# A change to a kernel

A Trainium2 kernel in raw Bass. Each change is traced through the code before it is run; then its result is given, and at the end why.

## The inputs

The reference program's inputs, by name, type and shape:

~~~text
x: float32 [8, 512, 256]
ctx_1024: float32 [8, 1024, 256]
mask_1x1xSxS2_bk1: bool [1, 1, 512, 1024]
L0_xattn_w_q: float32 [256, 1024]
L0_xattn_w_k: float32 [256, 1024]
L0_xattn_w_v: float32 [256, 1024]
L0_xattn_w_o: float32 [1024, 256]
L0_ffn_kernel: float32 [256, 256]
L0_ffn_bias: float32 [256]
L0_ffn_a: float32 [256, 16]
L0_ffn_b: float32 [16, 256]
~~~

## The kernel

This version passes the check below. Parts that the changes do not touch are left out, as marked.

~~~python
import concourse.bass as bass
from concourse import mybir
from contextlib import ExitStack
fp32 = mybir.dt.float32
fp16 = mybir.dt.float16
i32 = mybir.dt.int32
u8 = mybir.dt.uint8
ALU = mybir.AluOpType
ACT = mybir.ActivationFunctionType
AX = mybir.AxisListType
P = 128
EPS = 1e-5
# ... lines 13 to 19 left out
WS = 64.0
def xattn_ffn(nc, x, ctx_in, mask, w_q, w_k, w_v, w_o, kern, bias, lora_a, lora_b, out):
    B, S, D = x.shape
    K = ctx_in.shape[1]
    HD = w_q.shape[1]
    DH = 64
    H = HD // DH
    R = lora_a.shape[1]
    ST, KT, DT, HT = S // P, K // P, D // P, HD // P
    NG = H // GROUP
    PV_BEHIND, HALF_BUFS, TURN_BUFS = 3, 3, 4
# ... lines 31 to 40 left out
    with es:
        def sb(name, shape, dt=fp32):
            return es.enter_context(nc.sbuf_tensor(name, shape, dt))
        def sem(name):
            return es.enter_context(nc.semaphore(name))
        ident = sb("ident", [P, P])
# ... lines 47 to 56 left out
        bias_all = sb("bias_all", [P, D])
# ... lines 58 to 64 left out
        arena = sb("arena", [P, ARENA // 4])
# ... lines 66 to 68 left out
            def take(self, shape, dt=fp32):
                n = 1
                for s in shape:
                    n *= s
                words = n if dt in (fp32, i32) else n // 2
                a = arena[:, self.at:self.at + words]
                self.at += words
                assert self.at * 4 <= ARENA, self.at * 4
                if dt != fp32:
                    a = a.bitcast(dt)
                names = [f"a{i}" for i in range(len(shape))]
                if len(shape) == 1:
                    return a
                return a.rearrange(f"p ({' '.join(names)}) -> p {' '.join(names)}",
                                   **{m: s for m, s in zip(names[1:], shape[1:])})
# ... lines 84 to 89 left out
        g_x = g.take([ST, D])
        g_c = g.take([KT, D])
        g_xn = g.take([ST, D])
# ... lines 93 to 100 left out
        g_o = g.take([HD])
# ... lines 102 to 109 left out
        g_x1 = g.take([D])
        g_x1b = g.take([D])
        g_x2 = g.take([D])
        g_x2T = g.take([DT, P])
        g_y = g.take([2, D])
# ... lines 115 to 121 stand in the diff
        f_ffn_lo = f.take([DT, D], fp16)
        c_in = [f.take([2, D]) for _ in range(2)]
        x_in = f.take([ST, D])
        xn = f.take([ST, D])
        xT_hi = f.take([DT, S], fp16)
        xT_lo = f.take([DT, S], fp16)
        cT_hi = f.take([DT, 2, WINDOW], fp16)
        cT_lo = f.take([DT, 2, WINDOW], fp16)
        f_k = [f.take([2, HT, WINDOW], fp16) for _ in range(2)]
        v_hi = [f.take([H, DH + 1], fp16) for _ in range(2)]
        v_lo = [f.take([H, DH + 1], fp16) for _ in range(2)]
        vr = [f.take([H, DH + 1], fp16) for _ in range(2)]
        an = Layout()
        an.at = f.at
# ... lines 136 to 142 left out
        probs = [f.take([GROUP, WINDOW]) for _ in range(2)]
        p_half = [f.take([3, GROUP, P], fp16) for _ in range(HALF_BUFS)]
# ... lines 145 to 150 stand in the diff
        x1 = f.take([D])
        x1b = [f.take([D]) for _ in range(2)]
        x2 = f.take([D])
        x2T_hi = f.take([DT, P], fp16)
        x2T_lo = f.take([DT, P], fp16)
        spare = mask_u8.rearrange("p t k -> p (t k)").bitcast(fp32).rearrange("p (i d) -> p i d", d=D)
# ... lines 157 to 171 left out
        ps_a = es.enter_context(nc.psum_tensor("ps_a", [P, 2, 1024], fp32))
        gp_s = ps_a
        ps_b = [es.enter_context(nc.psum_tensor(f"ps_b{i}", [P, 512], fp32)) for i in range(4)]
# ... lines 175 to 179 left out
        p_lora, p_bias = ps_b[0], ps_a[:, 1, 512:1024]
        p_item = ps_b[1:4]
# ... lines 182 to 194 left out
        ffn_max_all = sem("ffn_max_all")
        aT_made = sem("aT_made")
# ... lines 197 to 202 stand in the diff
        g_ones = sem("g_ones")
        gx_loaded = sem("gx_loaded")
# ... lines 205 to 229 left out
        split_hi = sem("split_hi")
        split_lo = [sem(f"split_lo{i}") for i in range(4)]
        scaled = sem("scaled")
        ffn_split = sem("ffn_split")
        ffn_steps = sem("ffn_steps")
# ... lines 235 to 241 left out
        xn_made = sem("xn_made")
        item_made = sem("item_made")
        item_hi = sem("item_hi")
        item_done = sem("item_done")
# ... lines 246 to 273 left out
        for t in range(KT):
            for c in range(HD // 512):
# ... lines 276 to 280 left out
        def item_evacuation(eng, kind, i, j, src, copy, scale_copy):
# ... lines 282 to 291 left out
        NS = ST * NG
        NT = B * ST
        LAST = B * NS
        SLOTS = LAST + 3 * NG
        LANES = 3
        PROJ = [["c", "x0"], ["x1"], ["k0"], ["k1", "k2"],
                ["k3", "q0"], [], ["q1"], ["q2"],
                ["q3", "q4"], [], ["q5"], ["q6"],
# ... lines 300 to 306 stand in the diff
            late = [(name, k // NG - back) for name, back in LATE[k % NG] if 0 <= k // NG - back < NT]
            return proj, late
        items_at, hi_at = [len(ALL_PROJ)], [len(ALL_PROJ)]
        for k in range(SLOTS):
            proj, late = slot_items(k)
            assert len(proj) + len(late) <= LANES
            items_at.append(items_at[k] + len(proj) + len(late))
            hi_at.append(hi_at[k] + len(proj) + sum(name in SPLIT for name, _ in late))
        class Slot:
            def __init__(self, k):
                self.k = k
                self.u, self.batch, self.par = k % NS, k // NS, k // NS % 2
                self.t, self.g = self.u // NG, self.u % NG
                self.proj, self.late = slot_items(k)
                self.norm_ahead = k < LAST - 2 * NS
            def before(self):
                return Slot(self.k - 1)
            def bank(self, i):
                return (items_at[self.k] + i) % LANES
            def item(self, i, more=0):
                return items_at[self.k] + i + more
            def hi_item(self, i, more=0):
                return hi_at[self.k] + i + more
        class Start:
            k, batch, par, proj = -1, -1, 1, ALL_PROJ
            def item(self, i, more=0):
                return i + more
# ... lines 334 to 360 stand in the diff
            sp.dma_start(x_in, x_v[1]).then_inc(x_loaded, 16)
# ... lines 362 to 368 left out
            def slot(s):
                if s.k < LAST:
                    turn_probs(s.k)
                if s.u == 1 and s.norm_ahead:
                    sp.wait_ge(xn_made, ST * (s.batch + 2))
                    sp.dma_start(x_in, x_v[s.batch + 2]).then_inc(x_loaded, 16)
# ... lines 375 to 383 left out
            for k in range(SLOTS):
                slot(Slot(k))
            for i in range(2):
                sp.wait_ge(out_stored[i], 16 * (NT // 2 + 1))
        def fast_pool(pool):
# ... lines 389 to 394 left out
            def norm(n):
# ... lines 396 to 398 left out
                nc.gpsimd.tensor_tensor(ln_shift, ln_minus, ln_rstd, ALU.mult).then_inc(ln_rstd_made, 1)
            def rest_parts(i):
                return p_half[i][:, 2].rearrange("p e (c k) -> p e c k", c=P // REST)
            def split_probs(k):
# ... lines 403 to 413 left out
                nc.gpsimd.tensor_tensor(lo_main, main, hi_main, ALU.subtract)
                pool.wait_ge(p_hi_made, 2 * k + 2)
                nc.gpsimd.tensor_tensor(rests[:, :, 2, :], rest, rests[:, :, 0, :], ALU.subtract).then_inc(p_lo_made, 1)
# ... lines 417 to 423 stand in the diff
            def slot(s):
# ... lines 425 to 427 left out
                if s.g == 2 and 0 <= tile < NT:
                    pool.wait_ge(t_var_made, tile + 1)
                    nc.gpsimd.tensor_tensor(t_rstd, t_var, neg_half[:, 0:1], ALU.pow).then_inc(t_pow_made, 1)
                    pool.wait_ge(t_pow_made, tile + 1)
# ... lines 432 to 438 stand in the diff
            for k in range(SLOTS):
                slot(Slot(k))
        def fast_act(act):
            def item(s, i, name):
                par = 1 - s.par
                kind, j = name[0], int(name[1:] or 0)
                act.wait_ge(item_made, s.item(i, 1))
                bank = p_item[s.bank(i)]
                if kind == "c":
                    src = bank[:, :].rearrange("p (d t k) -> p d t k", d=DT, t=2)
                    nc.scalar.activation(cT_hi[:, :, :, 0:P], src, ACT.Copy)
                    ins = nc.scalar.activation(cT_hi[:, :, 0, P:WINDOW], src[:, :, 1, 0:REST], ACT.Copy)
                elif kind == "x":
                    ins = nc.scalar.activation(xT_hi[:, j, :], bank[:, :], ACT.Copy)
                elif kind == "k":
                    a, z = K_TILES * j, K_TILES * (j + 1)
                    ins = nc.scalar.activation(
                        f_k[par][:, 0, a:z, :],
                        bank[:, 0:(z - a) * WINDOW].rearrange("p (m k) -> p m k", m=z - a), ACT.Copy)
                elif kind == "v":
                    n = H // 2
                    ins = nc.scalar.activation(v_hi[par][:, n * j:n * (j + 1), 0:DH],
                                               bank[:, :].rearrange("p (h d) -> p h d", h=n), ACT.Copy,
                                               scale=span[:, KEEP:KEEP + 1])
                elif kind == "r":
                    n = H // 2
                    ins = nc.scalar.activation(vr[par][:, n * j:n * (j + 1), 0:DH],
                                               bank[:, :].rearrange("p (h d) -> p h d", h=n), ACT.Copy,
                                               scale=span[:, REST_KEEP:REST_KEEP + 1])
                else:
                    ins = nc.scalar.activation(f_q[par][:, 0, j, :], bank[:, :], ACT.Copy)
                ins.then_inc(item_hi, 1)
            def exps(k):
                act.wait_ge(max_made, k + 1)
                if k >= 2:
                    act.wait_ge(p_lo_made, k - 1)
                for h in range(GROUP):
                    ins = nc.scalar.activation(probs[k % 2][:, h, :],
                                               p_scores[k % 2][:, h % 2, h // 2 * WINDOW:(h // 2 + 1) * WINDOW],
                                               ACT.Exp, bias=neg_max[k % 2][:, h:h + 1], scale=F_EXP)
                ins.then_inc(exp_made, 1)
            def norm_apply(t, n):
                act.wait_ge(ln_rstd_made, n)
                nc.scalar.activation(xn[:, t, :], x_in[:, t, :], ACT.Identity, bias=ln_shift[:, t:t + 1],
                                     scale=ln_rstd[:, t:t + 1]).then_inc(xn_made, 1)
            def tail_item(s, i, name):
                act.wait_ge(item_made, s.item(i, 1))
                bank = p_item[s.bank(i)]
                if name == "n":
                    ins = nc.scalar.activation(x2T_hi.rearrange("p t q -> p (t q)"), bank[:, 0:D], ACT.Copy)
                else:
                    m = slice(HT // 2 * int(name[1]), HT // 2 * (int(name[1]) + 1))
                    ins = nc.scalar.activation(oT_hi[:, m, :].rearrange("p t q -> p (t q)"), bank[:, :], ACT.Copy)
# ... lines 492 to 504 stand in the diff
                for name, tile in s.late:
                    if name == "n":
                        act.wait_ge(t_rstd_made, tile + 1)
                        nc.scalar.activation(x2, x1, ACT.Identity, bias=t_shift[:, :], scale=t_rstd[:, :]) \
                            .then_inc(x2_made, 1)
                if s.k < LAST - 1:
                    exps(s.k + 1)
                for i, name in enumerate(s.proj):
                    item(s, i, name)
                for i, (name, _) in enumerate(s.late):
                    if name in SPLIT:
                        tail_item(s, len(s.proj) + i, name)
                if s.norm_ahead and s.u >= NS - ST:
                    norm_apply(s.u - (NS - ST), s.batch + 3)
            for k in range(SLOTS):
                slot(Slot(k))
        def fast_dve(dve):
            links = [0]
            def link(ins):
                links[0] += 1
                ins.then_inc(f_chain, 1)
                dve.wait_ge(f_chain, links[0])
# ... lines 527 to 541 left out
            def item(s, i, name):
                par = 1 - s.par
                kind, j = name[0], int(name[1:] or 0)
                dve.wait_ge(item_hi, s.hi_item(i, 1))
# ... lines 546 to 553 left out
                elif kind == "k":
                    a, z = K_TILES * j, K_TILES * (j + 1)
                    ins = nc.vector.tensor_tensor(
                        f_k[par][:, 1, a:z, :],
                        bank[:, 0:(z - a) * WINDOW].rearrange("p (m k) -> p m k", m=z - a),
                        f_k[par][:, 0, a:z, :], ALU.subtract)
                elif kind == "v":
                    n = H // 2
                    ins = nc.vector.scalar_tensor_tensor(
                        out=v_lo[par][:, n * j:n * (j + 1), 0:DH], in0=bank[:, :].rearrange("p (h d) -> p h d", h=n),
                        scalar=span[:, KEEP:KEEP + 1], in1=v_hi[par][:, n * j:n * (j + 1), 0:DH], op0=ALU.mult,
                        op1=ALU.subtract)
                elif kind == "r":
                    n, low = H // 2, slice(REST, 2 * REST)
                    ins = nc.vector.scalar_tensor_tensor(
                        out=vr[par][low, n * j:n * (j + 1), 0:DH],
                        in0=bank[low, :].rearrange("p (h d) -> p h d", h=n), scalar=span[low, REST_KEEP:REST_KEEP + 1],
                        in1=vr[par][low, n * j:n * (j + 1), 0:DH], op0=ALU.mult, op1=ALU.subtract)
                else:
                    ins = nc.vector.tensor_tensor(f_q[par][:, 1, j, :], bank[:, :], f_q[par][:, 0, j, :],
                                                  ALU.subtract)
                ins.then_inc(item_done, 1)
            def maxima(k):
                dve.wait_ge(scored, k + 1)
                link(nc.vector.tensor_reduce(
                    p_max[k % 2].rearrange("p (i e) -> p e i", e=2),
# ... lines 580 to 603 stand in the diff
                bank = p_item[s.bank(i)]
                if name in SPLIT:
                    split_before = sum(other in SPLIT for other, _ in s.late[:i - len(s.proj)])
                    dve.wait_ge(item_hi, s.hi_item(len(s.proj) + split_before, 1))
                else:
                    dve.wait_ge(item_made, s.item(i, 1))
                if name[0] == "o":
                    m = slice(HT // 2 * int(name[1]), HT // 2 * (int(name[1]) + 1))
                    nc.vector.tensor_tensor(oT_lo[:, m, :].rearrange("p t q -> p (t q)"), bank[:, :],
                                            oT_hi[:, m, :].rearrange("p t q -> p (t q)"), ALU.subtract) \
                        .then_inc(item_done, 1)
                elif name == "n":
                    nc.vector.tensor_tensor(x2T_lo.rearrange("p t q -> p (t q)"), bank[:, 0:D],
                                            x2T_hi.rearrange("p t q -> p (t q)"), ALU.subtract).then_inc(item_done, 1)
                elif name == "w":
# ... lines 619 to 621 left out
                    nc.vector.scalar_tensor_tensor(out=x1, in0=bank[:, 0:D], scalar=1.0 / (WS * WS),
                                                   in1=x_res[:, tile % 2], op0=ALU.mult, op1=ALU.add) \
                        .then_inc(item_done, 1)
                    dve.wait_ge(item_done, s.item(i, 1))
                    link(nc.vector.bn_stats(t_stats, x1))
                    nc.vector.memset(wait_slot[:, :], 0.0)
                    link(nc.vector.bn_aggr(t_mv, t_stats))
                    nc.vector.tensor_scalar(t_minus, t_mv[:, 0:1], -1.0, None, ALU.mult)
                    nc.vector.tensor_scalar(t_var, t_mv[:, 1:2], EPS, None, ALU.add).then_inc(t_var_made, 1)
                else:
                    dve.wait_ge(x1b_made, tile + 1)
                    dve.wait_ge(out_stored[tile % 2], 16 * (tile // 2 + 1))
                    nc.vector.tensor_tensor(y[:, tile % 2], bank[:, 0:D], x1b[tile % 2], ALU.add).then_inc(out_made, 1)
                    dve.wait_ge(out_made, tile + 1)
                    dve.sem_inc(item_done, 1)
            def slot(s):
# ... lines 638 to 666 left out
        def fast_pe(pe):
            def wt(i, half):
                return (w_hi, w_lo)[half][i].rearrange("p (t n) -> p t n", t=HT if i == 3 else DT)
            def halves(dst, terms, first=True, last=True):
                n = 3 * len(terms)
                for j, (a_hi, a_lo, b_hi, b_lo) in enumerate(terms):
                    for i, (a, c) in enumerate(((a_hi, b_hi), (a_hi, b_lo), (a_lo, b_hi))):
                        at = 3 * j + i
                        mm = nc.tensor.matmul(dst, a, c, start=(first and at == 0), stop=(last and at == n - 1))
                return mm
            def claim(s, i):
                if s.k >= 0 or i >= LANES:
                    pe.wait_ge(item_done, s.item(i, 1 - LANES))
                return p_item[s.bank(i)]
            def item(s, i, name):
                kind, j = name[0], int(name[1:] or 0)
                bank = claim(s, i)
                if kind == "c":
                    b = s.batch + 1
                    pe.wait_ge(gathered[b % 2], 32 * (b // 2 + 1))
                    for d in range(DT):
                        for part in range(2):
                            mm = nc.tensor.transpose(bank[:, (2 * d + part) * P:(2 * d + part + 1) * P],
                                                     c_in[b % 2][:, part, d * P:(d + 1) * P], ident[:, :])
                elif kind == "x":
                    pe.wait_ge(xn_made, ST * (s.batch + 2))
                    for t in range(ST):
                        mm = nc.tensor.transpose(bank[:, t * P:(t + 1) * P], xn[:, t, j * P:(j + 1) * P], ident[:, :])
                elif kind == "k":
                    a, z = K_TILES * j, K_TILES * (j + 1)
                    for m in range(a, z):
                        cols = slice(m * P, (m + 1) * P)
                        mm = halves(bank[:, (m - a) * WINDOW:(m - a + 1) * WINDOW],
                                    [(wt(1, 0)[:, d, cols], wt(1, 1)[:, d, cols], cT_hi[:, d, 0, :],
                                      cT_lo[:, d, 0, :]) for d in range(DT)])
                elif kind == "q":
                    cols = slice(j * P, (j + 1) * P)
                    mm = halves(bank[:, :], [(wt(0, 0)[:, d, cols], wt(0, 1)[:, d, cols], xT_hi[:, d, :],
                                              xT_lo[:, d, :]) for d in range(DT)])
                else:
                    part = 0 if kind == "v" else 1
                    cols = slice(j * 512, (j + 1) * 512)
                    mm = halves(bank[:, :], [(cT_hi[:, d, part, 0:P], cT_lo[:, d, part, 0:P], wt(2, 0)[:, d, cols],
                                              wt(2, 1)[:, d, cols]) for d in range(DT)])
                mm.then_inc(item_made, 1)
# ... lines 712 to 718 stand in the diff
                par, t, grp = k // NS % 2, k % NS // NG, k % NG
                if t == 0:
                    pe.wait_ge(item_done, queries_done(k // NS, grp))
                if k >= 2:
                    pe.wait_ge(exp_made, k - 1)
                for i in range(2):
                    m = 2 * grp + i
                    for q_half, k_half in ((0, 0), (0, 1), (1, 0)):
                        for e in range(2):
                            own = slice(e * DH, (e + 1) * DH)
                            mm = nc.tensor.matmul(p_scores[k % 2][:, e, i * WINDOW:(i + 1) * WINDOW],
                                                  f_q[par][own, q_half, m, t * P:(t + 1) * P],
                                                  f_k[par][own, k_half, m, :],
                                                  start=(q_half + k_half == 0), stop=(q_half == 1))
                mm.then_inc(scored, 1)
            def weighted_values(k):
                par, grp = k // NS % 2, k % NG
# ... lines 736 to 738 left out
                turn, cols = pT[k % TURN_BUFS], DH + 1
                for e in range(GROUP):
                    h, dst = grp * GROUP + e, p_out[:, e * cols:(e + 1) * cols]
                    halves(dst, [(turn[:, 0, e, :], turn[:, 1, e, :], v_hi[par][:, h, :], v_lo[par][:, h, :])],
                           last=False)
                    mm = nc.tensor.matmul(dst, turn[:, 2, e, :], vr[par][:, h, :], start=False, stop=True)
# ... lines 745 to 760 stand in the diff
                    pe.wait_ge(attn_made, NG * tile + (2 if name == "o0" else 4))
                    for m in range(HT // 2):
                        c = int(name[1]) * HT // 2 + m
# ... lines 764 to 769 stand in the diff
                elif name == "n":
                    pe.wait_ge(x2_made, tile + 1)
# ... lines 772 to 777 stand in the diff
                mm.then_inc(item_made, 1)
            def slot(s):
                if s.k < LAST - 2:
                    scores(s.k + 2)
                if 0 <= s.k - PV_BEHIND < LAST:
                    weighted_values(s.k - PV_BEHIND)
                for i, name in enumerate(s.proj):
                    item(s, i, name)
                for i, (name, tile) in enumerate(s.late):
                    tail_item(s, len(s.proj) + i, name, tile)
            for k in range(SLOTS):
                slot(Slot(k))
# ... lines 790 to 798 stand in the diff
            after_setup(sp)
# ... lines 800 to 807 left out
                    sp.dma_start(out_v[b, t], g_y[:, t % 2, :]).then_inc(y_stored[t % 2], 16)
# ... lines 809 to 815 stand in the diff
                pool.wait_ge(g_var, b * (ST + 1) + 1)
                nc.gpsimd.tensor_tensor(rstd[:, :], var_eps[:, :], neg_half[:, :], ALU.pow).then_inc(g_rstd, 1)
                for t in range(ST):
# ... lines 819 to 822 left out
                    nc.gpsimd.tensor_tensor(g_x1b[:, :], g_x1[:, :], bias_all[:, :], ALU.add).then_inc(g_x1b_made, 1)
        def general_act(act):
# ... lines 825 to 827 left out
            with act.Fori(0, B) as b:
                for n in range(1, NI, 2):
                    kind, i, j = ITEMS[n]
                    act.wait_ge(g_item_made, b * NI + (n + 1))
                    item_evacuation(act, kind, i, j, gp_t[1],
                                    lambda o, s: nc.scalar.activation(o, s, ACT.Copy),
                                    lambda o, s: nc.scalar.activation(o, s, ACT.Copy, scale=SCALE)) \
                        .then_inc(g_item_act, 1)
                for u in range(NU):
# ... lines 837 to 839 left out
                    act.wait_ge(g_probsT, b * NU + (u + 2))
# ... lines 841 to 846 stand in the diff
            nc.vector.tensor_copy(g_mask, mask_u8[:, :, :]).then_inc(g_setup, 1)
            dve.wait_ge(g_setup, 1)
            nc.vector.tensor_scalar(g_mask, g_mask, MASKED, None, ALU.mult).then_inc(g_setup, 1)
# ... lines 850 to 852 left out
            nc.vector.tensor_scalar(g_nan, g_nan, MASKED, 0.0, ALU.mult, ALU.mult).then_inc(g_setup, 1)
            dve.wait_ge(g_setup, 4)
            LINKS = ST + 1 + NU + ST * 2
            with dve.Fori(0, B) as b:
                chain[0] = 0
                base = b * LINKS
                def link(ins, apart=False):
                    chain[0] += 1
                    ins.then_inc(g_dve, 1)
                    dve.wait_ge(g_dve, base + chain[0])
                    if apart:
                        nc.vector.memset(wait_slot[:, :], 0.0)
# ... lines 865 to 873 left out
                for t in range(ST):
                    nc.vector.tensor_scalar(g_xn[:, t, :], g_x[:, t, :], mean_var[:, t, 0:1], rstd[:, t:t + 1],
                                            ALU.subtract, ALU.mult).then_inc(g_xn_made, 1)
# ... lines 877 to 882 left out
                def mask_scores(u):
# ... lines 884 to 890 left out
                    nc.vector.tensor_scalar(g_max[:, 1:2], g_max[:, 0:1], -1.0, None, ALU.mult).then_inc(g_masked, 1)
                def norm_heads(u):
# ... lines 893 to 897 left out
                    nc.vector.tensor_scalar(g_o[:, h * DH:(h + 1) * DH], gp_o[:, 0:DH], g_inv[:, :],
                                            g_nan[:, u // H:u // H + 1], ALU.mult, ALU.add).then_inc(g_o_made, 1)
                mask_scores(0)
                for u in range(NU):
# ... lines 902 to 907 left out
                    if u % H == H - 1:
# ... lines 909 to 923 left out
                        nc.vector.tensor_scalar(g_x2[:, :], g_x1[:, :], mean_var[:, 0, 0:1], rstd[:, 0:1],
                                                ALU.subtract, ALU.mult).then_inc(g_x2_made, 1)
# ... lines 926 to 934 left out
        def general_pe(pe):
# ... lines 936 to 945 left out
            with pe.Fori(0, B) as b:
# ... lines 947 to 977 left out
                def scores(u):
                    t, h = u // H, u % H
                    lo = DH * (h % 2)
                    for c in range(K // 512):
                        mm = nc.tensor.matmul(gp_s[:, u % 2, c * 512:(c + 1) * 512],
                                              g_qT[lo:lo + DH, h // 2, t * P:(t + 1) * P],
                                              g_kT[lo:lo + DH, h // 2, c * 512:(c + 1) * 512], start=True, stop=True)
                    mm.then_inc(g_scores, 1)
# ... lines 986 to 1032 left out
        def path(eng, fast, general):
            eng.wait_ge(setup_done, 1)
            with eng.If(eng.value_load(flag[0:1, 0:1], min_val=0, max_val=1)):
                fast(eng)
            with eng.Else():
                general(eng)
        @block.sync
        def _(sp):
            sp.dma_start(mask_u8[:, :, :], mask_v).then_inc(mask_loaded, 16)
            sp.dma_start(x_in, x_v[0]).then_inc(x_loaded, 16)
            for i in W_ORDER:
                sp.dma_start(raw_w[i].rearrange("p (t n) -> p t n", t=HT if i == 3 else DT),
# ... lines 1045 to 1047 left out
        def _(pool):
            nc.gpsimd.memset(ident[:, :], 0.0).then_inc(ident_made, 1)
            pool.wait_ge(ident_made, 1)
            nc.gpsimd.affine_select(out=ident[:, :], in_=ident[:, :], compare_op=ALU.not_equal, fill=1.0, base=0,
# ... lines 1052 to 1061 left out
            nc.gpsimd.iota(span[:, SLOT:SLOT + 1], pattern=[[0, 1]], base=0, channel_multiplier=1,
                           allow_small_or_imprecise_dtypes=True).then_inc(consts_made, 1)
# ... lines 1064 to 1070 stand in the diff
            act.dma_start(ffn_w[:, :, :], kern.rearrange("(t p) n -> p t n", p=P)).then_inc(ffn_loaded, 16)
            act.dma_start(a_sb[:, :, :], lora_a.rearrange("(t p) r -> p t r", p=P)).then_inc(ffn_loaded, 16)
            act.dma_start(b_sb[:, :], lora_b).then_inc(ffn_loaded, 16)
            act.dma_start(bias_row[:, :], bias.rearrange("(o n) -> o n", o=1)).then_inc(ffn_loaded, 16)
# ... lines 1075 to 1085 stand in the diff
            steps = [0]
            def link(ins):
                steps[0] += 1
                ins.then_inc(setup_dve, 1)
                dve.wait_ge(setup_dve, steps[0])
# ... lines 1091 to 1102 left out
            for t in range(ST):
                nc.vector.tensor_scalar(xn[:, t, :], x_in[:, t, :], ln_mv[:, t, 0:1], ln_rstd[:, t:t + 1],
                                        ALU.subtract, ALU.mult).then_inc(xn_made, 1)
# ... lines 1106 to 1111 left out
            link(nc.vector.tensor_scalar(penalty, masked, -8.0, None, ALU.mult))
            dve.wait_ge(ffn_loaded, 64)
            nc.vector.tensor_reduce(ffn_scale[:, 0:1], ffn_w[:, :, :].rearrange("p t n -> p (t n)"), AX.X, ALU.max,
                                    apply_absolute_value=True).then_inc(ffn_max_part, 1)
            dve.wait_ge(aT_made, 1)
# ... lines 1117 to 1122 stand in the diff
                                                op0=ALU.add, op1=ALU.max, accum_out=col(END)))
            link(nc.vector.tensor_scalar(col(FIRST), col(FIRST), -1.0, float(K), ALU.mult, ALU.add))
            link(nc.vector.tensor_scalar(col(T0), col(END), col(FIRST), float(WINDOW) - 0.5, ALU.subtract, ALU.is_lt))
            link(nc.vector.tensor_scalar(col(T1), col(FIRST), float(K) - 0.5, col(T0), ALU.is_lt, ALU.mult))
            link(nc.vector.tensor_scalar(col(T2), col(MIXED), 0.5, col(T1), ALU.is_lt, ALU.mult))
            link(nc.vector.tensor_copy(flag[:, :], col(T2)))
            nc.vector.tensor_scalar(col(FIRST), col(FIRST), float(K - 1), 0.0, ALU.min, ALU.max)
            link(nc.vector.tensor_scalar(col(T0), col(SLOT), 1.0 / REST, -0.5 * (REST - 1) / REST, ALU.mult,
                                         ALU.add))
            link(nc.vector.tensor_scalar(col(HEAD), col(T0), ROUND, ROUND, ALU.add, ALU.subtract))
            link(nc.vector.scalar_tensor_tensor(out=col(T0), in0=col(HEAD), scalar=-float(REST), in1=col(SLOT),
                                                op0=ALU.mult, op1=ALU.add))
# ... lines 1135 to 1137 left out
            for j in range(2):
                link(nc.vector.scalar_tensor_tensor(out=scratch, in0=key_no, scalar=col(SLOT + j), in1=counts,
                                                    op0=ALU.is_equal, op1=ALU.mult, accum_out=col(T2)))
                if j == 0:
                    link(nc.vector.tensor_copy(col(KEEP), col(T2)))
                else:
                    link(nc.vector.tensor_scalar(col(REST_KEEP), col(HEAD), 2.5, col(T2), ALU.is_lt, ALU.mult))
                    link(nc.vector.tensor_scalar(col(REST_ONE), col(HEAD), 1.0, col(REST_KEEP), ALU.not_equal, ALU.mult))
                link(nc.vector.tensor_scalar(col(T0), col(SLOT + j), col(FIRST), col(T2), ALU.subtract,
                                             ALU.mult))
                link(nc.vector.tensor_tensor(col(T1), col(T0), col(FIRST), ALU.add))
                link(nc.vector.tensor_scalar(key_rows[:, :, j], batch_row[:, :, j], col(T1), None, ALU.add))
# ... lines 1150 to 1155 stand in the diff
        @block.tensor
        def _(pe):
# ... lines 1158 to 1166 left out
            for d in range(DT):
                mm = nc.tensor.transpose(p_bias[0:R, d * P:(d + 1) * P], a_sb[:, d, :], ident[:, :])
            mm.then_inc(aT_made, 1)
            pe.wait_ge(aT_copied, 1)
            for d in range(DT):
                mm = nc.tensor.matmul(p_lora[:, d * D:(d + 1) * D], aT[:, d * P:(d + 1) * P], b_sb[:, :],
                                      start=True, stop=True)
            mm.then_inc(lora_made, 1)
            nc.tensor.matmul(p_bias[:, 0:D], ones_row[:, :], bias_row[:, :], start=True, stop=True) \
# ... lines 1176 to 1181 stand in the diff
            path(pe, fast_pe, general_pe)
_INS = ['x', 'ctx_1024', 'mask_1x1xSxS2_bk1', 'L0_xattn_w_q', 'L0_xattn_w_k', 'L0_xattn_w_v', 'L0_xattn_w_o',
        'L0_ffn_kernel', 'L0_ffn_bias', 'L0_ffn_a', 'L0_ffn_b']
_OUTS = [((8, 512, 256), 'float32')]
def kernel(**inputs):
# ... lines 1187 to 1196 left out
    for i, (shape, dtype) in enumerate(_OUTS):
# ... lines 1198 to 1203 left out
~~~

## The check

Each version is built for the chip and then run in the instruction-level simulator with its race detector on. The run must end, and the outputs must be finite and agree with the reference within bounds. A version can fail by a data race, a semaphore race, a deadlock, NaN or inf, wrong values, a read of memory that it has not written, or a refusal by the build. The simulator fills memory that was never written with NaN and refuses most reads of bytes that still belong to an earlier tile.

## Change 1, to the kernel above

~~~diff
--- before.py
+++ after.py
@@ -115,7 +115,9 @@
         f = Layout()
         f_q = [f.take([2, HT, S], fp16) for _ in range(2)]
         f_raw = Layout()
-        raw_w = [f_raw.take([DT * HD]) for _ in range(4)]
+        raw_q = f_raw.take([DT * HD])
+        f_raw.at = f.at // 2
+        raw_k, raw_v = f_raw.take([DT * HD]), f_raw.take([DT * HD])
         w_hi = [f.take([DT * HD], fp16) for _ in range(4)]
         w_lo = [f.take([DT * HD], fp16) for _ in range(4)]
         f_ffn_hi = f.take([DT, D], fp16)
@@ -145,6 +147,8 @@
         pT = [f.take([3, GROUP, P], fp16) for _ in range(TURN_BUFS)]
         neg_max = [f.take([GROUP]) for _ in range(2)]
         inv_sum = [f.take([GROUP]) for _ in range(2)]
+        f_raw.at = f.at
+        raw_w = [raw_q, raw_k, raw_v, f_raw.take([DT * HD])]
         attn = [f.take([HD]) for _ in range(2)]
         oT_hi = f.take([HT, P], fp16)
         oT_lo = f.take([HT, P], fp16)
@@ -197,6 +201,7 @@
         aT_copied = sem("aT_copied")
         lora_made = sem("lora_made")
         bias_made = sem("bias_made")
+        bias_copied = sem("bias_copied")
         setup_done = sem("setup_done")
         ffn_made = sem("ffn_made")
         g_setup = sem("g_setup")
@@ -300,7 +305,8 @@
                 ["q7", "v0"], [], ["v1"], ["r0", "r1"]]
         LATE = [[("n", 3)], [("w", 2)], [("f", 3), ("o0", 1)], [("o1", 1)]]
         K_TILES = 2
-        ALL_PROJ = [i for slot in PROJ for i in slot]
+        EARLY = ["x0", "x1", "q0", "q1", "q2"]
+        ALL_PROJ = EARLY + ["q3", "q4", "q5", "c", "q6", "k0", "k1", "q7", "k2", "k3", "v0", "v1", "r0", "r1"]
         SPLIT = ("o0", "o1", "n")
         def slot_items(k):
             proj = PROJ[k % NS] if k < LAST - NS else []
@@ -334,27 +340,31 @@
             hi_item = item
             def bank(self, i):
                 return i % LANES
-        W_ORDER = (1, 2, 0, 3)
+        W_ORDER = (0, 1, 2, 3)
+        SCALED_ORDER = (0, 2, 3)
         def split_low(eng, i):
-            eng.wait_ge(scaled, W_ORDER.index(i) + 1)
+            eng.wait_ge(scaled, SCALED_ORDER.index(i) + 1)
             eng.tensor_tensor(w_lo[i], raw_w[i], w_hi[i], ALU.subtract).then_inc(split_lo[i], 1)
-        def ffn_weights(dve):
-            steps = [0]
+        ffn_link = [0]
+        def ffn_grid(dve):
             def link(ins):
-                steps[0] += 1
+                ffn_link[0] += 1
                 ins.then_inc(ffn_steps, 1)
-                dve.wait_ge(ffn_steps, steps[0])
+                dve.wait_ge(ffn_steps, ffn_link[0])
             dve.wait_ge(ffn_max_all, 1)
             link(nc.vector.tensor_scalar(ffn_scale[:, 2:3], ffn_scale[:, 1:2], 1.0 / QMAX, None, ALU.mult))
             link(nc.vector.reciprocal(ffn_scale[:, 3:4], ffn_scale[:, 2:3]))
             link(nc.vector.tensor_scalar(ffn_t[:, :, :], ffn_w[:, :, :], ffn_scale[:, 3:4], ROUND, ALU.mult, ALU.add))
+        def ffn_weights(dve):
+            def link(ins):
+                ffn_link[0] += 1
+                ins.then_inc(ffn_steps, 1)
+                dve.wait_ge(ffn_steps, ffn_link[0])
             link(nc.vector.tensor_scalar(ffn_w[:, :, :], ffn_t[:, :, :], ROUND, QMAX, ALU.subtract, ALU.min))
             link(nc.vector.tensor_scalar(ffn_t[:, :, :], ffn_w[:, :, :], -8.0, ffn_scale[:, 2:3], ALU.max, ALU.mult))
             dve.wait_ge(lora_made, 1)
             link(nc.vector.tensor_tensor(ffn_w[:, :, :], ffn_t[:, :, :],
                                          p_lora[:, :].rearrange("p (t n) -> p t n", t=DT), ALU.add))
-            dve.wait_ge(bias_made, 1)
-            link(nc.vector.tensor_copy(bias_all[:, :], p_bias[:, 0:D]))
             dve.sem_inc(ffn_made, 1)
         def fast_sp(sp):
             sp.wait_ge(xn_made, ST)
@@ -417,7 +427,7 @@
             gather(0)
             for i in range(HALF_BUFS):
                 nc.gpsimd.memset(rest_parts(i)[:, :, 3, :], 0.0)
-            split_low(nc.gpsimd, 0)
+            split_low(nc.gpsimd, 2)
             gather(1)
             split_low(nc.gpsimd, 3)
             norm(2)
@@ -432,7 +442,7 @@
                     nc.gpsimd.tensor_tensor(t_shift, t_minus, t_rstd, ALU.mult).then_inc(t_rstd_made, 1)
                     nc.gpsimd.tensor_tensor(x1b[tile % 2], x1, bias_all[:, :], ALU.add).then_inc(x1b_made, 1)
                 if s.u == 1 and s.norm_ahead:
-                    pool.wait_ge(item_made, 1 if s.batch == 0 else items_at[s.k - 1 - NS] + 1)
+                    pool.wait_ge(item_made, ALL_PROJ.index("c") + 1 if s.batch == 0 else items_at[s.k - 1 - NS] + 1)
                     gather(s.batch + 2)
                 if s.u == 11 and s.norm_ahead:
                     norm(s.batch + 3)
@@ -492,13 +502,15 @@
                 ins.then_inc(item_hi, 1)
             s = Start()
             for i, name in enumerate(ALL_PROJ):
+                if name in EARLY:
+                    continue
                 item(s, i, name)
-                if name == "q1":
+                if name == "k1":
+                    exps(0)
+                if name == "v0":
                     for t in range(ST):
                         norm_apply(t, 2)
-                if name == "q5":
-                    exps(0)
-                if name == "v1":
+                if name == "r1":
                     act.wait_ge(ffn_made, 1)
                     nc.scalar.activation(f_ffn_hi, ffn_w[:, :, :], ACT.Copy).then_inc(split_hi, 1)
             def slot(s):
@@ -580,24 +592,30 @@
                     p_scores[k % 2][:, :, 0:2 * WINDOW].rearrange("p e (i k) -> p e i k", i=2), AX.X, ALU.max,
                     negate=True))
                 nc.vector.tensor_scalar(neg_max[k % 2], p_max[k % 2], F_EXP, None, ALU.mult).then_inc(max_made, 1)
-            split_low(nc.vector, 1)
             for i, name in enumerate(ALL_PROJ):
+                if name in EARLY[0:DT]:
+                    continue
+                if name == "q3":
+                    dve.wait_ge(split_hi, 2)
+                    nc.vector.scalar_tensor_tensor(out=w_lo[1], in0=raw_w[1], scalar=WS, in1=w_hi[1], op0=ALU.mult,
+                                                   op1=ALU.subtract).then_inc(split_lo[1], 1)
                 item(start, i, name)
-                if name == "k3":
+                if name == "q7":
                     for t in range(ST):
                         norm_stats(t, 32)
                     norm_var()
-                if name == "q2":
+                if name == "v0":
+                    ffn_grid(dve)
+                if name == "k3":
                     for par in range(2):
                         nc.vector.memset(v_lo[par][:, :, DH], 0.0)
                         nc.vector.tensor_scalar(v_hi[par][:, :, DH], ones_h[:, 0:H], span[:, KEEP:KEEP + 1], None, ALU.mult)
                         ins = nc.vector.tensor_scalar(vr[par][:, :, DH], ones_h[:, 0:H],
                                                       span[:, REST_ONE:REST_ONE + 1], None, ALU.mult)
                     ins.then_inc(keep_made, 1)
-                if name == "q5":
+                if name == "k1":
                     maxima(0)
-                if name == "q7":
-                    ffn_weights(dve)
+            ffn_weights(dve)
             dve.wait_ge(split_hi, 5)
             nc.vector.tensor_tensor(f_ffn_lo, ffn_w[:, :, :], f_ffn_hi, ALU.subtract).then_inc(ffn_split, 1)
             def tail_item(s, i, name, tile):
@@ -712,7 +730,7 @@
             def queries_done(batch, grp):
                 last = f"q{2 * grp + 1}"
                 if batch == 0:
-                    return ALL_PROJ.index(last) + 1
+                    return max(ALL_PROJ.index(last), ALL_PROJ.index(f"k{grp}")) + 1
                 u = next(u for u in range(NS) if last in PROJ[u])
                 return Slot((batch - 1) * NS + u).item(PROJ[u].index(last), 1)
             def scores(k):
@@ -745,16 +763,17 @@
                 mm.then_inc(pv_made, 1)
             start = Start()
             for i, name in enumerate(ALL_PROJ):
-                if name in ("k0", "v0", "q0"):
-                    pe.wait_ge(split_lo[{"k0": 1, "v0": 2, "q0": 0}[name]], 1)
+                if name in EARLY:
+                    continue
+                if name in ("k0", "v0"):
+                    pe.wait_ge(split_lo[{"k0": 1, "v0": 2}[name]], 1)
                 item(start, i, name)
-                if name == "q5":
+                if name == "k1":
                     scores(0)
-            pe.wait_ge(ffn_made, 1)
-            scores(1)
+                if name == "k2":
+                    pe.wait_ge(bias_copied, 1)
+                    scores(1)
             pe.wait_ge(keep_made, 1)
-            pe.wait_ge(split_lo[3], 1)
-            pe.wait_ge(ffn_split, 1)
             def tail_item(s, i, name, tile):
                 bank = claim(s, i)
                 if name[0] == "o":
@@ -764,6 +783,8 @@
                         mm = nc.tensor.transpose(bank[:, m * P:(m + 1) * P],
                                                  attn[tile % 2][:, c * P:(c + 1) * P], ident[:, :])
                 elif name == "w":
+                    if tile == 0:
+                        pe.wait_ge(split_lo[3], 1)
                     pe.wait_ge(item_done, items_at[s.k - 1])
                     mm = halves(bank[:, 0:D], [(oT_hi[:, m, :], oT_lo[:, m, :], wt(3, 0)[:, m, :],
                                                 wt(3, 1)[:, m, :]) for m in range(HT)])
@@ -772,6 +793,8 @@
                     for d in range(DT):
                         mm = nc.tensor.transpose(bank[:, d * P:(d + 1) * P], x2[:, d * P:(d + 1) * P], ident[:, :])
                 else:
+                    if tile == 0:
+                        pe.wait_ge(ffn_split, 1)
                     pe.wait_ge(item_done, items_at[s.k - 1])
                     mm = halves(bank[:, 0:D], [(x2T_hi[:, d, :], x2T_lo[:, d, :], f_ffn_hi[:, d, :],
                                                 f_ffn_lo[:, d, :]) for d in range(DT)])
@@ -790,9 +813,10 @@
         def after_setup(eng):
             for i in range(4):
                 eng.wait_ge(raw_loaded[i], 16)
-            eng.wait_ge(scaled, 4)
+            eng.wait_ge(split_hi, 4)
+            eng.wait_ge(scaled, len(SCALED_ORDER))
             eng.wait_ge(split_lo[0], 1)
-            eng.wait_ge(split_lo[2], 1)
+            eng.wait_ge(item_hi, len(EARLY))
             eng.wait_ge(ffn_made, 1)
             eng.wait_ge(xn_made, ST)
         def general_sp(sp):
@@ -809,7 +833,6 @@
             for i in range(2):
                 sp.wait_ge(y_stored[i], 16 * (B * ST // 2 + 1))
         def general_pool(pool):
-            split_low(nc.gpsimd, 0)
             after_setup(pool)
             nc.gpsimd.memset(g_v[:, :, :, DH:DH + 1], 1.0).then_inc(g_ones, 1)
             with pool.Fori(0, B) as b:
@@ -841,6 +864,7 @@
                     nc.scalar.activation(g_pT[:, KT // 2:KT, :].rearrange("p t q -> p (t q)"), gp_t[1][:, :],
                                          ACT.Copy).then_inc(g_pT_act, 1)
         def general_dve(dve):
+            ffn_grid(dve)
             ffn_weights(dve)
             after_setup(dve)
             chain = [0]
@@ -1064,7 +1088,7 @@
             pool.wait_ge(consts_made, 7)
             pool.wait_ge(ln_var_made, 1)
             nc.gpsimd.tensor_tensor(ln_rstd, ln_var, neg_half[:, :], ALU.pow).then_inc(ln_rstd_made, 1)
-            split_low(nc.gpsimd, 2)
+            split_low(nc.gpsimd, 0)
             path(pool, fast_pool, general_pool)
         @block.scalar
         def _(act):
@@ -1075,11 +1099,25 @@
             act.wait_ge(mask_loaded, 16)
             for t in range(ST - 1, ST):
                 nc.scalar.activation(mask_h[:, t, :], mask_u8[:, t, :], ACT.Copy).then_inc(mask_cast, 1)
-            for n, i in enumerate(W_ORDER):
+            def high(i):
                 act.wait_ge(raw_loaded[i], 16)
                 nc.scalar.activation(w_hi[i], raw_w[i], ACT.Copy, scale=WS).then_inc(split_hi, 1)
-                act.wait_ge(split_hi, n + 1)
+            def rescale(i):
+                act.wait_ge(split_hi, W_ORDER.index(i) + 1)
                 nc.scalar.activation(raw_w[i], raw_w[i], ACT.Copy, scale=WS).then_inc(scaled, 1)
+            high(0)
+            rescale(0)
+            for j in range(DT):
+                act.wait_ge(item_made, j + 1)
+                nc.scalar.activation(xT_hi[:, j, :], p_item[j][:, :], ACT.Copy).then_inc(item_hi, 1)
+            high(1)
+            high(2)
+            rescale(2)
+            for j in range(len(EARLY) - DT):
+                act.wait_ge(item_made, DT + j + 1)
+                nc.scalar.activation(f_q[0][:, 0, j, :], p_item[(DT + j) % LANES][:, :], ACT.Copy).then_inc(item_hi, 1)
+            high(3)
+            rescale(3)
             path(act, fast_act, general_act)
         @block.vector
         def _(dve):
@@ -1117,6 +1155,10 @@
             nc.vector.tensor_copy(aT[:, :], p_bias[0:R, 0:D]).then_inc(aT_copied, 1)
             link(nc.vector.scalar_tensor_tensor(out=scratch, in0=masked, scalar=0.5, in1=counts, op0=ALU.is_gt,
                                                 op1=ALU.mult, accum_out=col(MIXED)))
+            for j in range(DT):
+                dve.wait_ge(item_hi, j + 1)
+                nc.vector.tensor_tensor(xT_lo[:, j, :], p_item[j][:, :], xT_hi[:, j, :], ALU.subtract) \
+                    .then_inc(item_done, 1)
             link(nc.vector.tensor_tensor_reduce(out=scratch, in0=penalty, in1=key_left, scale=1.0, scalar=LOWEST,
                                                 op0=ALU.add, op1=ALU.max, accum_out=col(FIRST)))
             link(nc.vector.tensor_tensor_reduce(out=scratch, in0=penalty, in1=key_no, scale=1.0, scalar=LOWEST,
@@ -1150,6 +1192,8 @@
             dve.sem_inc(setup_done, 1)
             dve.wait_ge(ffn_max_turned, 1)
             nc.vector.tensor_reduce(ffn_scale[0:1, 1:2], p_max_row, AX.X, ALU.max).then_inc(ffn_max_row, 1)
+            dve.wait_ge(bias_made, 1)
+            nc.vector.tensor_copy(bias_all[:, :], p_bias[:, 0:D]).then_inc(bias_copied, 1)
             dve.wait_ge(ffn_max_spread, 1)
             nc.vector.tensor_copy(ffn_scale[:, 1:2], p_max_all).then_inc(ffn_max_all, 1)
             path(dve, fast_dve, general_dve)
@@ -1176,6 +1220,21 @@
                 .then_inc(bias_made, 1)
             pe.wait_ge(ffn_max_part, 1)
             nc.tensor.transpose(p_max_row, ffn_scale[:, 0:1], ident[:, :]).then_inc(ffn_max_turned, 1)
+            w_q_hi, w_q_lo = (w[0].rearrange("p (t n) -> p t n", t=DT) for w in (w_hi, w_lo))
+            pe.wait_ge(xn_made, ST)
+            for j in range(DT):
+                for t in range(ST):
+                    mm = nc.tensor.transpose(p_item[j][:, t * P:(t + 1) * P], xn[:, t, j * P:(j + 1) * P], ident[:, :])
+                mm.then_inc(item_made, 1)
+            pe.wait_ge(split_lo[0], 1)
+            pe.wait_ge(item_done, DT)
+            for j in range(len(EARLY) - DT):
+                cols = slice(j * P, (j + 1) * P)
+                for d in range(DT):
+                    for i, (w, x_half) in enumerate(((w_q_hi, xT_hi), (w_q_hi, xT_lo), (w_q_lo, xT_hi))):
+                        mm = nc.tensor.matmul(p_item[(DT + j) % LANES][:, :], w[:, d, cols], x_half[:, d, :],
+                                              start=(d == 0 and i == 0), stop=(d == DT - 1 and i == 2))
+                mm.then_inc(item_made, 1)
             pe.wait_ge(ffn_max_row, 1)
             nc.tensor.matmul(p_max_all, ones_row[:, :], ffn_scale[0:1, 1:2], start=True, stop=True) \
                 .then_inc(ffn_max_spread, 1)
~~~

### Trace

1. Diff, in order.
 - Raw weights: `raw_q` at the start of the arena, `raw_k, raw_v` from `f.at // 2`, `raw_w[3]` after `inv_sum`.
 - New semaphore `bias_copied`.
 - `EARLY` and a new `ALL_PROJ`.
 - `W_ORDER`, `SCALED_ORDER`; `ffn_grid` split from `ffn_weights`, with a shared `ffn_link`.
 - Pool: `split_low` 0 in setup and 2 in the fast path; the gather guard becomes the index of "c".
 - ACT, DVE and PE start loops skip early items; `exps(0)`, `maxima(0)`, `scores(0)`, `scores(1)`, the norm and the ffn move.
 - `queries_done` adds keys; the waits on `split_lo[3]` and `ffn_split` move to first use.
 - `after_setup` and the general functions change.
 - Setup gains x0 and x1 on PE, ACT and DVE, q0 to q2 on PE and ACT, and the bias copy.

2. Sizes. The "v" items give HD = 1024, HT = 8, H = 16; S = 512, D = 256, DT = 2, ST = 4. `f_q` is two of 4096 words, so `f.at` is 8192 when `f_raw.at = f.at // 2` runs. `raw_q` holds words 0..2048, `raw_k` 4096..6144, `raw_v` 6144..8192. `raw_w[3]` is 2048 words, exactly the two `attn` buffers. `f` itself does not grow.

3. Does an early q overwrite `raw_q` while it is still read? ACT writes `f_q[0][:, 0, j, :]`, words 256j onward, inside `raw_q`. Its last reader is Pool's `split_low(nc.gpsimd, 0)`. PE executes `pe.wait_ge(split_lo[0], 1)` before any q matmul, and ACT waits `item_made` at DT + j + 1. Ordered.

4. `raw_k`, `raw_v` against `f_q[1]`: that buffer is first written in slot 4 ("q0", par 1). DVE reads `raw_k` before start item q3, and PE waits `split_lo[2]` before v0. Both reads precede slot 4 through the item chain.

5. `raw_w[3]` against `attn`: Pool reads it in `split_low(nc.gpsimd, 3)`, issued before its slots. The first `attn` write needs `pv_made`, hence turned probabilities that Pool split. The Trainium skill's page "PSUM — Partial Sum Buffer" says the GpSimd queue is strict FIFO, and its page "GPSIMD Engine Reference" that a core reaches a later instruction only after its share of the earlier one. The `an` temporaries also start below this region; their sizes are left out (136 to 142), so an overlap in setup cannot be decided.

6. Counts of high halves. ACT runs high(0), rescale(0), x0, x1, high(1), high(2), rescale(2), q0..q2, high(3), rescale(3). `rescale(2)` waits `split_hi` 3, correct for index 2. `split_low` waits `scaled` 1, 2 and 3 for weights 0, 2 and 3. DVE waits `split_hi` 2 for weight 1 and computes `raw_w[1]*WS - w_hi[1]`, with `raw_w[1]` left unscaled. The factor 64 is exact, and all operands are in SBUF.

7. Early banks. x0, x1 use `p_item` 0, 1; q0, q1, q2 use (2 + j) % 3 = 2, 0, 1, the same as `Start.bank`. PE waits `item_done` DT = 2 before reusing banks 0 and 1, and this also covers `xT_lo`. DVE then does q0..q2 in its start loop with `item_hi` 3, 4, 5. q3 (index 5) claims at `item_done` 3, which is q0. These agree.

8. Does setup deadlock? DVE blocks on `item_hi` 1 before `setup_done`. ACT needs `raw_loaded[0]` and `item_made` 1; PE needs `xn_made` 4 and `ffn_max_part`, both issued earlier on DVE. Pool's `split_low(0)` needs only `scaled` 1. PE's q matmuls need no later DVE step. DVE then waits `ffn_max_turned`, already issued by PE. No cycle.

9. Start loop. The order is x0 x1 q0 q1 q2 q3 q4 q5 c q6 k0 k1 q7 k2 k3 v0 v1 r0 r1, indices 0 to 18, still 19 items. `scores(0)` waits max(3, 10) + 1 = 11, k0 finished; `scores(1)` 12; groups 2 and 3 need 14 and 15. `maxima(0)` follows k1 on DVE and `exps(0)` follows k1 on ACT, so neither waits on an item behind itself. `norm_apply` after v0 needs `norm(2)`, whose statistics follow q7. ACT waits `ffn_made` after r1, and DVE's `ffn_weights` needs from ACT only r1's `item_hi`, already given. No cycle here either.

10. Gather guard: "c" is index 8, so Pool waits `item_made` 9 before reloading `c_in[0]`; PE's transposes out of it carry exactly that count.

11. PE no longer waits `ffn_made` before the slots, while `ffn_weights` reads `p_lora` in `ps_b[0]`. Could `weighted_values(0)` write that bank early, if `p_out` lies there? It runs in slot 3. Slot 2's k0 claims item 22 + 1 - 3 = 20, slot 0's "c" on DVE, which comes after `ffn_weights`. PE passes this wait first, so the order stands.

12. Bias: `scores(1)` may overwrite `p_bias`. PE waits `bias_copied`, and k2's claim (`item_done` 11) already places DVE past setup. However, PE may write `p_max_all` while DVE copies `p_bias`, since both follow `ffn_max_row`. If they share a bank, this collides; the line defining `p_max_all` is left out.

13. Late uses: "w" of tile 0 waits `split_lo[3]` and "f" of tile 0 waits `ffn_split` before their matmuls; later tiles follow on the same PE queue. `keep_made` is still awaited before weighted values.

14. General path. `ffn_link = [0]` is created once, where the old `steps = [0]` was local to each call. `path` builds `fast(eng)` first: three links in `ffn_grid`, three in `ffn_weights`, leaving 6. `general_dve` then builds `ffn_grid` with waits 7, 8, 9. At run time that branch has incremented `ffn_steps` only to 1 at the first link, and waits for 7. No added line resets it, so the general branch would hang if taken.

15. Is it taken? `flag` comes from the mask through T0, T1, T2; the only named mask is `mask_1x1xSxS2_bk1`, whose contents are not shown. The windowed fast path appears to be built for this shape, and the untaken branch executes nothing. The hang is then real in the code but probably unmet by this run.

16. Forecast: the executed fast path closes in every count examined. Its riskiest new access is ACT's early write of `f_q[0]` over `raw_q`, closed by `pe.wait_ge(split_lo[0], 1)`. The remaining risks are the general branch's hang, the unseen bank of `p_max_all`, and the unseen extent of `an`. A pass is more likely than not.

Verdict before the run: it passes the check (chance of passing: 62 in 100).

### Result

The version failed with a data race.

~~~text
RaceCondition: Single-core race (core 0)
READ(arena) without proper synchronization with prior op WRITE(arena) which is Activation instruction #21, but this READ is only synchronized with Activation instructions through #20.
Prior Instruction I-2072 : ACT Activation wait:S[item_made]>=9 out=[dt.float16@arena_set+41984:[[95232, 128], [160, 4], [1, 128]]] in=[dt.float32@ps_b3_set:[[512, 128], [1, 512]], 0, 1, 0] func=ActivationFunctionType.Copy 
Current Instruction I-7903 :  PE Matmult wait:S[item_done]>=8 out=[dt.float32@ps_b2_set:[[512, 128], [1, 160]]] in=[dt.float16@arena_set+41984:[[95232, 128], [1, 160]], dt.float16@arena_set+18432:[[95232, 128], [1, 128]]] start_tensor_calc=True stop_tensor_calc=False tile_size=(128, 128) tile_position=(0, 0) 
~~~

## Trying a fix

The prior instruction is ACT's first copy of start item "c": it waits `item_made` 9 and writes `cT_hi` from `ps_b3`, the bank of index 8. The current one is PE's k0 matmul, which reads `cT_hi[:, d, 0, :]` into `ps_b2`, the bank of index 10. Its only ordering is `claim`: 10 + 1 - 3 = 8 items done, so items 0 to 7, not "c". Before, "c" was index 0 and k0 index 3, whose claim of 1 covered it. The new `ALL_PROJ` puts only q6 between them. k0 needs `item_done` 9, which also covers ACT's second copy and DVE's `cT_lo`. A wait beside k0's existing one keeps the new order. The slots keep their distance: k0 at 22 claims 20, and "c" is 19. All later readers follow k0 on PE.

~~~diff
--- before.py
+++ after.py
@@ -768,4 +768,6 @@
                 if name in ("k0", "v0"):
                     pe.wait_ge(split_lo[{"k0": 1, "v0": 2}[name]], 1)
+                if name == "k0":
+                    pe.wait_ge(item_done, ALL_PROJ.index("c") + 1)
                 item(start, i, name)
                 if name == "k1":
~~~

The index of "c" gives 9, which DVE raises only after ACT's `item_hi` for that item. DVE and ACT need nothing from k0 to finish "c", so no cycle arises. What may still show lies later: DVE's fill of column `DH` after k3 is unordered with ACT's v0 write, though their elements are disjoint. The general branch's shared `ffn_link` would hang if taken, which looks unlikely here. A pass is likely. Chance of passing: 82 in 100.

The patched version passed the check.

The pass confirms that k0's missing wait was the race: 9 completed items order both halves of "c" before the read. It cures the fault, with nothing added for the other items. PE can no longer start k0 while "c" is being finished, but the new order stands. Moving "c" one place earlier, before "q5", would also serve, by the claim alone. The general branch's wait count stays unmended, and the patched version was not run on a chip.

## Why change 1 failed

The rule is in the code: `claim` waits for the item `LANES` places earlier because it frees a bank, and it orders data only for producers at least that far back. The passing kernel had exactly that distance, so a bank wait happened to serve as the data wait. The Trainium skill's "Trainium Architecture — The Big Picture" calls unsynchronised concurrent access a real hazard, so a chip could multiply stale bytes.

The trace in hindsight. Step 9 went wrong. It listed the new order, then tested the `scores` counts and looked for cycles in `maxima`, `exps`, the norm and the `ffn_made` wait, ending "No cycle here either." It never asked which wait orders `cT_hi[:, d, 0, :]` in PE's "k" item. Step 7 had already computed a claim for q3; the same formula for k0, set beside step 10's count for "c", would have shown the gap before the run. Step 16's forecast of a pass, resting on "closes in every count examined", inherited the omission, as no step counted that claim. Its choice of ACT's early write of `f_q[0]` as the riskiest new access was wrong: that access is ordered, and the unordered one was k0's read of `cT_hi`.

Step 14's second fault holds by the printed code: `ffn_link` reaches 6 while `fast` is built, so the general branch's first link would wait for 7 after one increment. The patched version still has it: the pass shows only that the run did not take that branch. Whether `p_max_all` shares a bank with `p_bias`, left open by step 12, stays unseen.

To carry over. When a reorder shortens the distance between a producer item and its consumer, recompute the bank-claim wait as a data wait: with `LANES` banks it covers only items at least `LANES` earlier, so a nearer producer needs its own wait unless another wait already orders it.
